# A change to a kernel

A Trainium2 kernel in raw Bass. Each change is traced through the code before it is run; then its result is given, and at the end why.

## The inputs

From the reference program:

~~~python
kernel_name = 'mk_decoder_preln_d4_seqx_r8_e8f1c8'
~~~

The reference program's inputs, by name, type and shape:

~~~text
x: float32 [4, 512, 128]
ctx_1024: float32 [4, 32, 128]
L0_attn_W_kv: float32 [128, 32]
L0_attn_g_kv: float32 [32]
L0_attn_W_kdec: float32 [32, 128]
L0_attn_W_vdec: float32 [32, 128]
L0_attn_W_q: float32 [128, 64]
L0_attn_W_qdec: float32 [64, 128]
L0_attn_W_krope: float32 [128, 512]
L0_attn_W_qrope: float32 [64, 512]
L0_attn_W_o: float32 [128, 128]
L0_xattn_Wq: float32 [128, 128]
L0_xattn_bq: float32 [128]
L0_xattn_Wk: float32 [128, 128]
L0_xattn_bk: float32 [128]
L0_xattn_Wv: float32 [128, 128]
L0_xattn_bv: float32 [128]
L0_xattn_Wo: float32 [128, 128]
L0_xattn_bo: float32 [128]
L0_ffn_rms_weight: float32 [128]
L0_ffn_gate_w: float32 [8, 128]
L0_ffn_w1: float32 [8, 448, 128]
L0_ffn_w2: float32 [8, 128, 448]
L0_ffn_w3: float32 [8, 448, 128]
L1_attn_Wq: float32 [128, 128]
L1_attn_Wk: float32 [128, 128]
L1_attn_Wv: float32 [128, 128]
L1_attn_Wo: float32 [128, 128]
L1_xattn_Wq: float32 [128, 128]
L1_xattn_bq: float32 [128]
L1_xattn_Wk: float32 [128, 128]
L1_xattn_bk: float32 [128]
L1_xattn_Wv: float32 [128, 128]
L1_xattn_bv: float32 [128]
L1_xattn_Wo: float32 [128, 128]
L1_xattn_bo: float32 [128]
L1_ffn_gate_w: float32 [128, 64]
L1_ffn_shared_gate_w: float32 [128, 1]
L1_ffn_shared_gate_up_w: float32 [128, 512]
L1_ffn_shared_down_w: float32 [256, 128]
L1_ffn_expert_gate_up_w: float32 [64, 128, 128]
L1_ffn_expert_down_w: float32 [64, 64, 128]
L2_attn_w_q: float32 [128, 128]
L2_attn_w_k: float32 [128, 128]
L2_attn_w_v: float32 [128, 128]
L2_attn_w_o: float32 [128, 128]
L2_attn_rel_emb: float32 [65, 8]
L2_ffn_gate_w: float32 [128, 8]
L2_ffn_gate_b: float32 [8]
L2_ffn_w1: float32 [8, 128, 512]
L2_ffn_b1: float32 [8, 512]
L2_ffn_w2: float32 [8, 512, 128]
L2_ffn_b2: float32 [8, 128]
L2_ffn_ws1: float32 [128, 512]
L2_ffn_bs1: float32 [512]
L2_ffn_ws2: float32 [512, 128]
L2_ffn_bs2: float32 [128]
L3_attn_wq: float32 [128, 64]
L3_attn_wk: float32 [128, 64]
L3_attn_wv: float32 [128, 64]
L3_attn_fcq_w: float32 [64, 1024]
L3_attn_fcq_b: float32 [1024]
L3_attn_fck_w: float32 [64, 1024]
L3_attn_fck_b: float32 [1024]
L3_attn_fcv_w: float32 [64, 1024]
L3_attn_fcv_b: float32 [1024]
L3_attn_fco_w: float32 [1024, 128]
L3_attn_fco_b: float32 [128]
L3_xattn_Wq: float32 [128, 128]
L3_xattn_bq: float32 [128]
L3_xattn_Wk: float32 [128, 128]
L3_xattn_bk: float32 [128]
L3_xattn_Wv: float32 [128, 128]
L3_xattn_bv: float32 [128]
L3_xattn_Wo: float32 [128, 128]
L3_xattn_bo: float32 [128]
L3_ffn_router_w: float32 [16, 128]
L3_ffn_bias: float32 [16]
L3_ffn_gate_w: float32 [16, 128, 128]
L3_ffn_up_w: float32 [16, 128, 128]
L3_ffn_down_w: float32 [16, 128, 128]
L3_ffn_sh_gate_w: float32 [128, 256]
L3_ffn_sh_up_w: float32 [128, 256]
L3_ffn_sh_down_w: float32 [256, 128]
~~~

## The kernel

This version passes the check below. Parts that the changes do not touch are left out, as marked.

~~~python
import numpy as np
import concourse.bass as bass
from concourse import mybir
from contextlib import ExitStack
F32 = mybir.dt.float32
BF16 = mybir.dt.bfloat16
F32R = mybir.dt.float32r
ALU = mybir.AluOpType
ACT = mybir.ActivationFunctionType
AX = mybir.AxisListType
B, S, D, H, M = 4, 512, 128, 16, 32
T = B * S
NC = 4
NEG = -1.0e30
class Pack:
    def __init__(self):
        self.at, self.n = {}, 0
    def add(self, name, rows, cols):
        self.at[name] = (self.n, rows, cols)
        self.n += cols
def layouts():
    L = [Pack() for _ in range(4)]
# ... lines 23 to 44 left out
    for name, r, c in (("wqk", 128, 128), ("wv", 128, 128), ("fqk", 128, 1024), ("fv", 128, 512),
# ... lines 46 to 48 left out
                       ("xbq", 128, 1), ("xbk", 128, 1), ("xbv", 1, 128), ("xbo", 128, 1),
                       ("gate", 128, 16), ("bias", 128, 16)):
        p.add(name, r, c)
# ... lines 52 to 58 stand in the diff
    c = {}
    i = np.arange(128)
    c["id"] = np.eye(128)
# ... lines 62 to 72 left out
            co[j * 16 + h, j, h] = 1
    c["corr"] = co.reshape(128, 256)
    for n in (4, 8, 16):
# ... lines 76 to 81 stand in the diff
    c["eps6"] = np.full((128, 1), 1e-6)
    return c
def stack_tables():
# ... lines 85 to 88 left out
        for part in range(2):
# ... lines 90 to 118 left out
def pack_inputs(a):
    L, C = layouts()
# ... lines 121 to 123 left out
        for name, (at, r, c) in p.at.items():
# ... lines 125 to 133 left out
    res = {}
# ... lines 135 to 153 left out
    E = a["L2_attn_rel_emb"]
# ... lines 155 to 197 left out
    up = np.concatenate([a["L2_ffn_w1"].transpose(1, 0, 2).reshape(128, 32, 128), a["L2_ffn_ws1"].reshape(128, 4, 128)], 1)
    dn = np.concatenate([a["L2_ffn_w2"].reshape(32, 128, 128), a["L2_ffn_ws2"].reshape(4, 128, 128)], 0).transpose(1, 0, 2)
    res["f2"] = np.stack([up, dn], 2).reshape(128, -1)
    g = np.concatenate([a["L3_ffn_gate_w"], a["L3_ffn_sh_gate_w"].reshape(128, 2, 128).transpose(1, 0, 2)], 0)
    u = np.concatenate([a["L3_ffn_up_w"], a["L3_ffn_sh_up_w"].reshape(128, 2, 128).transpose(1, 0, 2)], 0)
# ... lines 203 to 208 stand in the diff
    res["cmask"] = np.where(i[None, :] <= i[:, None], 0.0, NEG)
    return {k: np.ascontiguousarray(x, dtype=np.float32) for k, x in res.items()}
WK = 21760
class Signal:
    def __init__(self, sem, step=1):
        self.sem, self.step, self.n, self.at = sem, step, 0, {}
    def up(self, key):
        self.n += self.step
        assert self.at.get(key, self.n) == self.n, key
        self.at[key] = self.n
        return self.sem, self.step
    def same(self, key):
        self.at[key] = self.n
    def __getitem__(self, key):
        return self.sem, self.at.get(key, 0)
    def __contains__(self, key):
        return key in self.at
def either(key, *signals):
# ... lines 227 to 230 left out
class Unwritten:
    def then_inc(self, sem, n):
        return self
class Eng:
    def __init__(self, e):
        self.e, self.seen = e, {}
    def wait_ge(self, sem, v):
        if self.e is not None and self.seen.get(sem.name, 0) < v:
            self.e.wait_ge(sem, v)
            self.seen[sem.name] = v
    def matmul(self, o, l, r, start=True, stop=True):
        return self.e.matmul(o, l, r, start=start, stop=stop) if self.e else Unwritten()
    def transpose(self, o, i, identity):
        n = i.shape[0]
        return self.e.transpose(o, i, identity[0:n, 0:n]) if self.e else Unwritten()
    def activation(self, o, i, f, bias=0.0, scale=1.0, accum=None):
        if not self.e:
            return Unwritten()
        if accum is None:
            return self.e.activation(o, i, f, bias=bias, scale=scale)
        return self.e.activation(o, i, f, bias=bias, scale=scale, accum_out=accum)
    def tt(self, o, a, b, op):
        return self.e.tensor_tensor(o, a, b, op) if self.e else Unwritten()
    def ts(self, o, a, s1, op0, s2=None, op1=None):
# ... lines 255 to 259 left out
    def stt(self, o, a, s, b, op0, op1):
        return self.e.scalar_tensor_tensor(out=o, in0=a, scalar=s, in1=b, op0=op0, op1=op1) if self.e else Unwritten()
    def copy(self, o, i):
        return self.e.tensor_copy(o, i) if self.e else Unwritten()
    def reduce(self, o, i, op, neg=False):
        return self.e.tensor_reduce(o, i, AX.X, op, negate=neg) if self.e else Unwritten()
    def add_min(self, o, a, b, low, accum):
# ... lines 267 to 272 stand in the diff
        return self.e.memset(o, v) if self.e else Unwritten()
    def max8(self, o, i):
# ... lines 275 to 279 left out
    def dma_start(self, o, i):
        return self.e.dma_start(o, i) if self.e else Unwritten()
    def drain(self):
        return self.e.drain() if self.e else Unwritten()
class Slots:
    def __init__(self, items):
        self.items, self.taken, self.of, self.before = items, [], {}, {}
    def take(self, key):
        n = len(self.taken)
        self.of[key] = self.items[n % len(self.items)]
        self.before[key] = self.taken[n - len(self.items)] if n >= len(self.items) else None
        self.taken.append(key)
        return self.of[key]
    def __getitem__(self, key):
        return self.of[key]
class Banks(Slots):
    def __init__(self, items):
        super().__init__(items)
        self.last, self.out, self.turn, self.at = [None] * len(items), [False] * len(items), 0, {}
# ... lines 299 to 304 left out
        self.of[key], self.before[key], self.last[i], self.out[i] = self.items[i], self.last[i], key, True
# ... lines 306 to 315 left out
def view(ap, *dims):
    return bass.AP(ap.tensor, ap.offset, [list(ap.ap[0])] + [list(x) for x in dims])
def R(ap):
    return ap.bitcast(F32R)
def ch(c):
    return slice(c * 512, (c + 1) * 512)
def tile(c):
    return slice(c * 128, (c + 1) * 128)
class Stage:
    def __init__(self, tag):
        self.tag = tag
    def pe(self, e):
        pass
    def act(self, e):
        pass
    def dve(self, e):
        pass
    def pool(self, e):
        pass
    def sp(self, e):
        pass
class Kit:
    def __init__(self, nc, ins, ctx):
        self.nc, self.ins, self.ctx = nc, ins, ctx
        self.L, self.C = layouts()
        L = self.L
        self.signals = {}
        self.xT = self.sb("xT_sb", T)
        self.lnT = self.sb("lnT_sb", T)
# ... lines 345 to 348 left out
        self.fw = self.sb("fw_sb", self.FN)
# ... lines 350 to 356 left out
        self.banks = ctx.enter_context(nc.psum_tensor("ps", [128, 8 * 512], F32))
        self.ps = [self.banks[:, ch(i)] for i in range(8)]
        self.areas = 0
        self.summed = self.event("summed")
        self.exped = self.event("exped")
        self.made_a = self.event("made_a")
        self.maxed = self.event("maxed")
        self.made_v = self.event("made_v")
        self.made_g = self.event("made_g")
        self.ended = self.event("ended")
        self.weights = [self.event(f"w{i}", 16) for i in range(4)]
        self.ffn = [self.event(f"f{i}", 16) for i in range(4)]
    def event(self, name, step=1):
        s = self.signals[name] = Signal(self.ctx.enter_context(self.nc.semaphore("s_" + name)), step)
# ... lines 371 to 378 stand in the diff
    def wt(self, l, name, a=0, b=None):
        at, r, c = self.L[l].at[name]
        return self.wr[l % 2][0:r, at + a:at + (c if b is None else b)]
class Area:
    def __init__(self, k, *more, parts=0):
        n, k.areas = k.areas, k.areas + 1
        self.parts, self.np, self.nr = None, 0, parts
# ... lines 386 to 394 left out
    def part(self, cols):
        self.np += cols
        assert self.np <= self.nr, self.np
        return self.parts[:, self.np - cols:self.np]
    def skip(self, n):
        self.seg[0][1] = n
    def get(self, cols, rows=128):
# ... lines 402 to 406 left out
    def ring(self, n, cols, rows=128):
        return Slots([self.get(cols, rows) for _ in range(n)])
# ... lines 409 to 411 left out
    def __init__(self, k, tag):
        super().__init__(tag)
        self.k = k
        A = Area(k)
        self.xc, self.sq, self.r = A.get(T), A.get(T), A.get(16)
    def pe(self, e):
        k, t = self.k, self.tag
        for c in range(NC):
            e.matmul(k.ps[c][:, :], k.cst("mean"), k.xT[:, ch(c)]).then_inc(*k.summed.up((t, "mean", c)))
        self.roots_pe(e)
# ... lines 422 to 430 left out
                ins = e.matmul(k.ps[c][:, tile(i)], sq[:, tile(4 * c + i)], k.cst("id"))
# ... lines 432 to 460 left out
    def __init__(self, k, tag, hT, sq, r):
        Stage.__init__(self, tag)
        self.k, self.hT, self.sq, self.r = k, hT, sq, r
    def pe(self, e):
        self.roots_pe(e)
    def act(self, e):
        k, t = self.k, self.tag
        for c in range(NC):
            e.activation(self.sq[:, ch(c)], k.lnT[:, ch(c)], ACT.Square).then_inc(*k.made_a.up((t, "square", c)))
        self.roots_act(e, "eps6")
# ... lines 471 to 477 left out
class Cross(Stage):
    def __init__(self, k, tag, l, masked):
        super().__init__(tag)
        self.k, self.l, self.masked = k, l, masked
        A = Area(k)
        self.kT, self.c4, self.Kb, self.Vb = A.get(128), A.get(512), A.get(2048), A.get(2048)
        self.Q, self.P, self.PT = A.ring(2, 512), A.ring(6, 512), A.ring(3, 512)
        self.O, self.st = A.ring(2, 512), A.ring(6, 64)
        ps = k.ps
        self.Sb, self.Tb, self.Ob, self.Mb = Slots([ps[0], ps[1]]), Slots([ps[2], ps[3]]), Slots([ps[4], ps[5]]), Slots([ps[6], ps[7]])
# ... lines 488 to 547 left out
                    ins = e.transpose(self.Tb[i][:, tile(c)], self.P[i][:, tile(c)], k.cst("id"))
# ... lines 549 to 584 left out
    def dve(self, e):
# ... lines 586 to 595 left out
        for what, i in self.order:
            if what == "scores":
                X, P, s = self.Sb[i][:, :], self.P[i], self.st[i]
# ... lines 599 to 609 left out
            elif what == "weights":
                P, s = self.P[i], self.st[i]
# ... lines 612 to 631 left out
        A = Area(k)
        self.Q, self.kT, self.Kb, self.Vb = A.get(4 * 544), A.get(128), A.get(2048), A.get(2048)
        self.cr, self.P = A.get(2048), [A.get(520) for _ in range(2)]
# ... lines 635 to 637 left out
        self.Mb = [k.ps[6], k.ps[7]]
# ... lines 639 to 642 left out
        Mb = self.Mb
# ... lines 644 to 756 left out
    def __init__(self, k, tag):
        super().__init__(tag)
        self.k = k
        A = Area(k)
        self.a = [A.get(512, rows=32) for _ in range(2)]
# ... lines 762 to 768 left out
            e.matmul(k.ps[2 + b % 2][:, :], k.ctxF[:, tile(b)], self.a[b % 2]).then_inc(*k.summed.up((t, "output", b)))
# ... lines 770 to 775 left out
    def dve(self, e):
        k, t = self.k, self.tag
        for b in range(B):
            e.wait_ge(*k.summed[t, "output", b])
            e.tt(k.xT[:, ch(b)], k.xT[:, ch(b)], k.ps[2 + b % 2][:, :], ALU.add).then_inc(*k.made_v.up((t, "output", b)))
# ... lines 781 to 788 left out
    def sp(self, e):
        for raw, (name, _) in zip(self.raw, self.tabs):
            e.dma_start(raw, self.k.ins[name]).then_inc(*self.picks.up("all" if name == self.tabs[-1][0] else name))
    def pool(self, e):
        k, t = self.k, self.tag
        for raw, (name, to) in zip(self.raw, self.tabs):
            e.wait_ge(*self.picks["all"])
            e.copy(R(to), raw).then_inc(*k.made_g.up((t, name)))
class Attention(Stage):
    def __init__(self, k, tag, l, nJ, nR, by_query, causal, lag):
        super().__init__(tag)
        self.k, self.l, self.nJ, self.nR, self.by_query, self.causal, self.lag = k, l, nJ, nR, by_query, causal, lag
        self.order = []
        self.obias, self.rel = None, None
    def buffers(self, A):
        ps = self.k.ps
        self.Sb, self.Tb, self.Ob, self.Mb = Slots(ps[0:3]), Slots(ps[3:5]), Slots(ps[5:6]), Banks(ps[6:8])
        self.P, self.PT, self.O = A.ring(4, 512), A.ring(5 if self.causal else 6, 512), A.ring(2, 512)
        self.wide = A.get(512)
        self.mx, self.acc = A.ring(8, 1), A.ring(3, 32)
    shared = {"wide": "scaled", "output": "added"}
# ... lines 810 to 820 left out
        def step():
            for x in list(bg):
                if next(x, bg) is bg:
                    bg.remove(x)
# ... lines 825 to 841 left out
        for _ in self.prepare(0, 0):
# ... lines 843 to 912 left out
                    ins = e.transpose(self.Tb[i][:, tile(kt)], self.P[i][:, tile(kt)], k.cst("id"))
# ... lines 914 to 936 left out
                    ins = e.matmul(X[:, tile(c)], self.wide[:, tile(c)], k.cst("id"))
# ... lines 938 to 983 left out
        ins = e.activation(o, i, ACT.Copy) if made is k.made_a else e.copy(o, i)
# ... lines 985 to 989 left out
        before = None
# ... lines 991 to 1028 left out
    def pool(self, e):
        for what, i in self.order:
            self.prepare_pool(e, what, i)
# ... lines 1032 to 1038 left out
        self.shared = self.shared | {"turn": "turn read", "sine": "sine read", "value": "value", "stack": "stack read", "near": "near",
                                     "weights": "weights", "near values": "near values", "near output": "near output"}
        A = Area(k, (k.fw, 0, k.FN), (k.wr[1], 2560, k.WR[1]), parts=11264)
# ... lines 1042 to 1044 left out
        self.tmp, self.qf, self.kf = A.get(512), A.get(512), A.get(512)
# ... lines 1046 to 1112 left out
    def pool(self, e):
        self.rel.begin_pool(e)
        super().pool(e)
# ... lines 1116 to 1155 left out
        X = self.Mb["stack", i][:, :]
        ins = e.activation(o, X, ACT.Copy) if made is k.made_a else e.copy(o, X)
# ... lines 1158 to 1240 left out
        self.R, self.PS = A.get(512), A.ring(2, 512)
# ... lines 1242 to 1246 left out
        for _ in range(7):
# ... lines 1248 to 1254 left out
    def rows(self, d, u):
        return bass.AP(d.tensor, u * 32 * 1024, [[1024, 32], [1, 1024]])
# ... lines 1257 to 1305 left out
                ins = e.transpose(X[:, tile(c)], self.PS[i][:, tile(c)], k.cst("id"))
# ... lines 1307 to 1323 left out
        X = k.stages["attn2"].Mb[what, i]
# ... lines 1325 to 1339 left out
        before = (b, qt - 2) if qt > 1 else (b - 1, qt + 2)
# ... lines 1341 to 1385 left out
        before = (b, qt - 2) if qt > 1 else (b - 1, qt + 2)
# ... lines 1387 to 1399 left out
class Turned(Stage):
# ... lines 1401 to 1410 left out
    def buffers(self, A, nO=6, nW=6):
# ... lines 1412 to 1414 left out
        self.Ob, self.Mb = Slots([k.ps[6]]), Banks([k.ps[7]])
        self.P, self.O = A.ring(nW, 1024), A.ring(nO, 512)
        self.M = A.ring(2, 512)
        self.wide, self.inv = A.get(512), A.get(16)
    shared = {"turned": "inverse", "wide": "scaled", "output": "added"}
# ... lines 1420 to 1422 left out
        steps = 4 * nP
        units = [bg + (t, p) for bg in groups for t in range(4) for p in range(nP)]
        turned = lambda m: units[m][0:2] + (self.kts[units[m][2]], units[m][3])
# ... lines 1426 to 1491 left out
        for _ in range(self.rest):
# ... lines 1493 to 1571 left out
                    ins = e.transpose(X[:, tile(c)], self.wide[:, tile(c)], k.cst("id"))
# ... lines 1573 to 1623 left out
            ins = e.transpose(X[:, tile(c)], self.O[i][:, tile(c)], self.k.cst("id"))
# ... lines 1625 to 1631 left out
        X = self.maxima_bank(i)
# ... lines 1633 to 1635 left out
            ins = e.transpose(X[:, tile(c)], self.M[i][:, tile(c)], k.cst("id"))
# ... lines 1637 to 1673 left out
    def dve(self, e):
        k, t, at = self.k, self.tag, self.at
        self.clear_dve(e)
        before = None
        for what, i in self.order:
            if what == "both":
# ... lines 1680 to 1683 left out
                M = self.M[b, g]
# ... lines 1685 to 1740 left out
    shared = Turned.shared | {"maxima": "maxima"}
    at = 24
    def stacks(self, A, nK, nQ=2):
# ... lines 1744 to 1769 left out
    def rows(self, u, h):
        return slice(64 * u[3] + 32 * h, 64 * u[3] + 32 * h + 32)
# ... lines 1772 to 1781 left out
        X = self.pair["stack", i]
# ... lines 1783 to 1791 left out
        X = self.pair["stack", i]
# ... lines 1793 to 1811 left out
    shared = Eights.shared | {"value": "value"}
    def __init__(self, k):
        super().__init__(k, "attn1", 1, 4, 2, False)
        A = Area(k, (k.fw, 0, k.FN), parts=10768)
# ... lines 1816 to 1819 left out
        self.tmp, self.f = A.ring(2, 512), A.ring(2, 512)
# ... lines 1821 to 2087 left out
class Attention3(Turned):
    shared = {"turned": "scaled", "output": "added", "narrow": "narrow", "bias": "bias", "maxima": "maxima", "queries": "queries",
              "keys": "keys", "value": "value"}
    at = 0
# ... lines 2092 to 2282 left out
    def prepare_pool(self, e, what, i):
# ... lines 2284 to 2291 left out
        if kt == 1:
# ... lines 2293 to 2295 left out
            e.tt(s, self.P[b, g, 0, 0], self.P[v], ALU.add).then_inc(*k.made_g.up((t, "sum", (b, g, 0))))
            k.made_g.same((t, "sum", (b, g, 1)))
# ... lines 2298 to 2303 stand in the diff
        self.k, self.l, self.x, self.E, self.wT = k, l, x, E, wT
        self.Mb = [k.ps[6], k.ps[7]]
# ... lines 2306 to 2310 left out
    def v3(self, s):
        return view(s, [self.E, 16], [1, self.E])
    def b3(self, s):
        return view(s, [1, 16], [0, self.E])
# ... lines 2315 to 2320 left out
    def pe(self, e):
        k, t, E = self.k, self.tag, self.E
        gate = k.wt(self.l, "gate")
# ... lines 2324 to 2338 left out
    def middle_pe(self, e):
        pass
    def dve(self, e):
        k, t, E = self.k, self.tag, self.E
# ... lines 2343 to 2357 left out
    def act(self, e):
        self.exp_act(e)
# ... lines 2360 to 2371 left out
    def norm_dve(self, e, key=None):
        st = self.st
# ... lines 2374 to 2381 left out
class Routing0(Routing):
    def __init__(self, k, A1, x, wT):
        super().__init__(k, "route0", 0, A1, x, 8, wT)
        self.t1, self.t2 = A1.get(1024), A1.get(1024)
    def choose_dve(self, e):
        self.shift_dve(e)
        e.wait_ge(*self.k.exped[self.tag, "w"])
        self.rank_dve(e, self.sel, self.w, 8, 2, self.t1, self.t2)
        self.norm_dve(e, (self.tag, "weights"))
class Routing2(Routing):
    def __init__(self, k, A1, x, wT):
        super().__init__(k, "route2", 2, A1, x, 8, wT)
        self.t1, self.t2 = A1.get(1024), A1.get(1024)
        self.bias = k.wt(2, "gateb")
    def choose_dve(self, e):
        self.rank_dve(e, self.sel, self.lg, 8, 2, self.t1, self.t2)
        self.shift_dve(e)
# ... lines 2399 to 2410 stand in the diff
                r = self.Mb[h][:, (i - 8 * h) * 64:(i - 8 * h) * 64 + 64]
                for i2 in range(i + 1):
# ... lines 2413 to 2418 stand in the diff
        e.wait_ge(*k.exped[t, "w"])
        for i in range(16):
            self.step(e, e.max8(st[:, 32 + 8 * i:40 + 8 * i], self.w[:, i * E:i * E + E]))
        for i in range(16):
# ... lines 2423 to 2446 stand in the diff
        self.s, self.gs, self.gq, self.pm = A1.get(256), A1.get(64), A1.get(64), A1.get(64)
        self.t1, self.t2 = A1.get(4096), A1.get(4096)
    def act(self, e):
        k, t = self.k, self.tag
        e.wait_ge(*k.made_v[t, "logits"])
        e.activation(self.lg, self.lg, ACT.Sigmoid).then_inc(*k.exped.up((t, "w")))
    def choose_dve(self, e):
# ... lines 2454 to 2458 left out
        first = True
        for i in range(4):
            for j in range(i + 1, 4):
# ... lines 2462 to 2464 left out
                first = False
# ... lines 2466 to 2471 left out
        st = self.st
        self.step(e, e.tt(self.w, self.lg, self.sel, ALU.mult))
        self.step(e, e.reduce(st[:, 0:16], self.v3(self.w), ALU.add))
        self.step(e, e.ts(st[:, 0:16], st[:, 0:16], 1e-20, ALU.add))
        self.step(e, e.reciprocal(st[:, 16:32], st[:, 0:16]))
# ... lines 2477 to 2486 stand in the diff
        self.S, self.F = A.ring(4, 512), A.ring(3, 512)
        self.H, self.A = A.parting(3, 768), A.parting(4, 1024)
# ... lines 2489 to 2510 left out
    def three(self, e, o, u, i, hi, lo, start, stop):
        h = self.H[u]
        wh, wl = R(h[:, i * 128:i * 128 + 128]), R(h[:, 384 + i * 128:384 + i * 128 + 128])
# ... lines 2514 to 2516 left out
    def pe(self, e):
        k, t, n = self.k, self.tag, len(self.units)
        for what, u, c in self.order:
# ... lines 2520 to 2529 left out
            elif what == "down":
                a = self.A[uc]
                e.wait_ge(*k.made_v[t, "parts", uc])
                self.three(e, k.ps[c][:, :], u, self.w - 1, a[:, 0:512], a[:, 512:1024], u == 0, u == n - 1 and self.l != 2
                           ).then_inc(*k.summed.up((t, "down", u, c)))
        if self.l == 2:
            for c in range(NC):
                e.wait_ge(*k.made_v["route2", "rows", c])
                e.matmul(k.ps[c][:, :], k.wt(2, "b2"), self.wT[0:8, ch(c)], start=False).then_inc(*k.summed.up((t, "end", c)))
    def act(self, e):
        k, t = self.k, self.tag
        for what, u, c in self.order:
            uc = (u, c)
            if what == "part":
                e.wait_ge(*k.ffn[self.l]["in"])
# ... lines 2545 to 2551 stand in the diff
                    e.wait_ge(*k.made_v[t, "product", self.S.before[uc]])
                else:
                    e.wait_ge(*k.made_v[t, "parts", self.S.before[uc]])
                b = 0.0 if self.bias is None else k.wt(self.l, self.bias, u, u + 1)
                e.activation(self.S[uc], self.G[uc][:, :], self.fn, bias=b).then_inc(*k.made_a.up((t, "hidden", uc)))
            elif what == "parts":
# ... lines 2558 to 2562 left out
                else:
                    e.wait_ge(*k.made_a[t, "hidden", uc])
                if self.A.before[uc] is not None:
                    e.wait_ge(*k.summed[(t, "down") + self.A.before[uc]])
                e.activation(R(self.A[uc][:, 0:512]), f, ACT.Copy).then_inc(*k.made_a.up((t, "parts", uc)))
    def dve(self, e):
        k, t = self.k, self.tag
        for what, u, c in self.order:
            uc = (u, c)
# ... lines 2572 to 2578 stand in the diff
                    e.wait_ge(*k.made_g[t, "weighed", uc])
                else:
                    e.wait_ge(*k.made_a[t, "hidden", uc])
                e.wait_ge(*k.summed[t, "up", u, c])
                e.wait_ge(*k.made_v[t, "parts", self.F.before[uc]])
                e.tt(self.F[uc], self.S[uc], self.U[uc][:, :], ALU.mult).then_inc(*k.made_v.up((t, "product", uc)))
            elif what == "parts":
                f = (self.F if self.gated else self.S)[uc]
                e.wait_ge(*k.made_a[t, "parts", uc])
                e.tt(R(self.A[uc][:, 512:1024]), f, self.A[uc][:, 0:512], ALU.subtract).then_inc(*k.made_v.up((t, "parts", uc)))
        n = len(self.units)
        for c in range(NC):
# ... lines 2591 to 2597 left out
            if self.l == 0:
                e.wait_ge(*k.made_v[t, "output", c])
                e.tt(x, x, k.lnT[:, ch(c)], ALU.add).then_inc(*k.made_v.up((t, "sum", c)))
    def pool(self, e):
        k, t = self.k, self.tag
        for what, u, c in self.order:
            if what == "up" and self.units[u][0] is not None:
                e.wait_ge(*k.made_a[t, "hidden", (u, c)])
                e.wait_ge(*self.spread[self.W.taken.index(u) % 2][u])
                s = self.S[u, c]
# ... lines 2608 to 2616 stand in the diff
                e.wait_ge(*k.made_g[t, "weighed", (self.W.before[u], NC - 1)])
            c = 128 // len(rows)
            for i, r in enumerate(rows):
                e.dma_start(self.W[u][i * c:i * c + c, :], bass.AP(self.scr.tensor, r * T, [[0, c], [1, T]])
                            ).then_inc(*self.spread[n % 2].up(u if i == len(rows) - 1 else (u, i)))
class Parts(Stage):
    def __init__(self, k, X):
        super().__init__("parts" + X.tag)
        self.k, self.X = k, X
    def act(self, e):
        X = self.X
        for c in range(NC):
            e.activation(R(X.xh[:, ch(c)]), X.x[:, ch(c)], ACT.Copy).then_inc(*self.k.made_a.up((self.tag, c)))
    def dve(self, e):
        X = self.X
        for c in range(NC):
            e.wait_ge(*self.k.made_a[self.tag, c])
            e.tt(R(X.xl[:, ch(c)]), X.x[:, ch(c)], X.xh[:, ch(c)], ALU.subtract)
class Store(Stage):
    def __init__(self, k, routing, scr, stored):
# ... lines 2637 to 2654 stand in the diff
        before.append(RootMean(k, "root_mean", hT, sq, A1.get(16)))
        r = Routing0(k, A1, hT, wT)
        units = []
        for p in range(4):
# ... lines 2659 to 2668 stand in the diff
        r = Routing2(k, A1, k.lnT, wT)
        units = [([u // 4], 0) for u in range(32)] + [(None, 0)] * 4
        X = Experts(k, 2, A, k.lnT, units, scr, stored, ACT.Gelu, False, "b1")
        X.wT = wT
    else:
        wT = A1.get(T, 16)
        r = Routing3(k, A1, k.lnT, wT)
        units = [([e], 0) for e in range(16)] + [(None, 0)] * 2
# ... lines 2677 to 2681 left out
    def __init__(self, k):
        super().__init__("shared")
        self.k = k
    def dve(self, e):
        k = self.k
        for o, i in ((k.cmb, k.cm[:, :]), (k.idb, k.cst("id")), (k.trib, k.cst("tri")), (k.oneb, k.cst("ones"))):
            e.copy(o[:, :], i)
def build(nc, ins, out, dbg=None):
    ctx = ExitStack()
    k = Kit(nc, ins, ctx)
    stored = k.event("stored", 16)
# ... lines 2693 to 2696 left out
    parts = [[Shared(k), a0.picks, a0], [Norm(k, "norm_cross0"), Cross(k, "cross0", 0, True)], ffn_stages(k, 0),
# ... lines 2698 to 2721 left out
    def pe(e):
        through(e, lambda s, e: s.pe(e))
    def act(e):
        through(e, lambda s, e: s.act(e))
    def dve(e):
        through(e, lambda s, e: s.dve(e))
    def pool(e):
        through(e, lambda s, e: s.pool(e))
    def sp(e):
# ... lines 2731 to 2759 left out
    with nc.Block() as block:
        @block.tensor
        def _(e):
            pe(Eng(e))
        @block.scalar
        def _(e):
            act(Eng(e))
        @block.vector
        def _(e):
            dve(Eng(e))
        @block.gpsimd
        def _(e):
            pool(Eng(e))
        @block.sync
        def _(e):
# ... lines 2775 to 2787 left out
~~~

## The check

Each version is built for the chip and then run in the instruction-level simulator with its race detector on. The run must end, and the outputs must be finite and agree with the reference within bounds. A version can fail by a data race, a semaphore race, a deadlock, NaN or inf, wrong values, a read of memory that it has not written, or a refusal by the build. The simulator fills memory that was never written with NaN and refuses most reads of bytes that still belong to an earlier tile. The race detector takes semaphore waits and drains, with what follows from them, as order. Queue order serves between TensorE's matmuls and transposes, except in the row-tile case below; on another engine it does not order a compute instruction's write after an earlier compute instruction's read, whatever the distance. It also counts as data races, when nothing orders them, two engines on one PSUM bank and 32-partition quadrant, reads included; two matmuls from different row tiles of one tiling mode into one bank and quadrant; and two Pool instructions in which different Q7 cores both read or both write the same 16 partitions, the cores being counted from each operand's start partition. A wait on an engine's compute instruction covers its earlier compute instructions. Most reads of SBUF or PSUM bytes last written under another tensor's name are refused, padding included.

## Change 1, to the kernel above

~~~diff
--- before.py
+++ after.py
@@ -52,7 +52,7 @@
     C = Pack()
     for name, r, c in (("id", 128, 128), ("mean", 128, 128), ("tri", 128, 128), ("ones", 128, 128),
                        ("hmask", 128, 16), ("vmask", 128, 512), ("corr", 128, 256),
-                       ("lt4", 128, 16), ("lt8", 128, 64), ("lt16", 128, 256), ("vm2", 128, 128), ("jmask", 128, 4), ("mrow", 128, 1), ("eps5", 128, 1), ("eps6", 128, 1)):
+                       ("lt4", 128, 16), ("lt8", 128, 64), ("lt16", 128, 256), ("vm2", 128, 128), ("jmask", 128, 4), ("place", 128, 1), ("either", 128, 2), ("mrow", 128, 1), ("eps5", 128, 1), ("eps6", 128, 1)):
         C.add(name, r, c)
     return L, C
 def constants():
@@ -76,6 +76,8 @@
         k = np.arange(n)
         c[f"lt{n}"] = np.broadcast_to(((k[None, :] < k[:, None]) * 1.0).reshape(1, n * n), (128, n * n))
     c["vm2"] = (i[:, None] % 16 == i[None, :] // 8) * 1.0
+    c["place"] = (i % 64 + 1.0)[:, None]
+    c["either"] = (i[:, None] // 64 == np.arange(2)[None, :]) * 1.0
     c["jmask"] = (i[:, None] // 32 == np.arange(4)[None, :]) * 1.0
     c["mrow"] = ((i % 32 == 24) | (i % 32 == 25))[:, None] * 1.0
     c["eps5"] = np.full((128, 1), 1e-5)
@@ -203,6 +205,8 @@
     d = np.concatenate([a["L3_ffn_down_w"], a["L3_ffn_sh_down_w"].reshape(2, 128, 128)], 0)
     res["f3"] = np.stack([g, u, d], 0).transpose(2, 1, 0, 3).reshape(128, -1)
     res["nat"] = stack_tables()
+    code = np.arange(1, T + 1)
+    res["code"] = np.stack([code, 1 / code])
     res["xT"] = a["x"].reshape(T, D).T
     res["ctxF"] = a["ctx_1024"].transpose(1, 0, 2).reshape(M, B * D)
     res["ctxT"] = a["ctx_1024"].reshape(B * M, D).T
@@ -267,6 +271,14 @@
         if not self.e:
             return Unwritten()
         return self.e.tensor_tensor_reduce(o, a, b, 1.0, low, ALU.add, ALU.min, accum)
+    def match(self, o, a, s, b, accum):
+        if not self.e:
+            return Unwritten()
+        return self.e.scalar_tensor_tensor(out=o, in0=a, scalar=s, in1=b, op0=ALU.is_equal, op1=ALU.mult, accum_out=accum)
+    def gather(self, o, table, at):
+        if not self.e:
+            return Unwritten()
+        return self.e.indirect_dma_start(o, None, table, bass.IndirectOffsetOnAxis(at, 0))
     def reciprocal(self, o, i):
         return self.e.reciprocal(o, i) if self.e else Unwritten()
     def memset(self, o, v):
@@ -371,8 +383,8 @@
         return s
     def sb(self, name, cols, dt=F32, rows=128):
         return self.ctx.enter_context(self.nc.sbuf_tensor(name, [rows, cols], dt))
-    def dram(self, name, shape):
-        return self.nc.dram_tensor("scr_" + name, shape, F32).ap()
+    def dram(self, name, shape, dt=F32):
+        return self.nc.dram_tensor("scr_" + name, shape, dt).ap()
     def cst(self, name):
         at, r, c = self.C.at[name]
         return self.wc[0:r, at:at + c]
@@ -2298,6 +2310,206 @@
         else:
             e.wait_ge(*k.made_g[t, "sum", (b, g, kt - 1)])
             e.tt(s, s, self.P[v], ALU.add).then_inc(*k.made_g.up((t, "sum", (b, g, kt))))
+class Sparse(Stage):
+    N = 32
+    def __init__(self, k, tab, pos, stored):
+        super().__init__("sparse")
+        self.k, self.tab, self.pos, self.stored = k, tab, pos, stored
+        C, P = 5 * T, 768
+        A = Area(k, parts=C + 3 * P + 3 * 3 * 256)
+        ring = lambda n, cols: [A.part(cols) for _ in range(n)]
+        self.C, self.H = ring(5, T), ring(3, P)
+        self.X, self.F, self.Y = ring(3, 256), ring(3, 256), ring(3, 256)
+        self.inverse = A.get(T)
+        self.B = [self.inverse[:, 1024 * i:1024 * i + 1024].bitcast(BF16) for i in range(2)]
+        self.code = A.get(T)
+        self.G = [A.get(192) for _ in range(4)]
+        self.S, self.Z = [A.get(128) for _ in range(3)], [A.get(128) for _ in range(3)]
+        self.acc = [A.get(2) for _ in range(4)]
+        self.at = [A.get(1).bitcast(mybir.dt.uint32) for _ in range(4)]
+        self.w, self.ww = [A.get(1) for _ in range(4)], [A.get(2) for _ in range(4)]
+        self.tmp = A.get(1024)
+        self.coded = Each(k, "coded", ("in", "inverse"))
+        self.spread = [k.event(f"places{i}", 16) for i in range(2)]
+        self.fetched = [k.event(f"fetched{i}", 16) for i in range(4)]
+    def bank(self, a):
+        return self.k.ps[4 + a][:, 0:128]
+    def steps(self):
+        return range(self.N + 5)
+    def due(self, p):
+        return 0 <= p < self.N
+    def pe(self, e):
+        for n in self.steps():
+            if self.due(n - 2):
+                self.turn_pe(e, n - 2)
+            if self.due(n - 4):
+                self.add_pe(e, n - 4, 0)
+            if self.due(n - 3):
+                self.down_pe(e, n - 3)
+            if self.due(n - 2):
+                self.up_pe(e, n - 2)
+            if self.due(n - 4):
+                self.add_pe(e, n - 4, 1)
+    def turn_pe(self, e, p):
+        k, t = self.k, self.tag
+        e.wait_ge(*self.fetched[p % 4][p])
+        e.wait_ge(*k.made_v[t, "token parts", p - 1])
+        e.transpose(self.bank(0), self.G[p % 4][:, 0:128], k.cst("id")).then_inc(*k.summed.up((t, "turned", p)))
+    def three(self, e, o, ah, al, bh, bl):
+        e.matmul(o, ah, bh, stop=False)
+        e.matmul(o, ah, bl, start=False, stop=False)
+        return e.matmul(o, al, bh, start=False)
+    def weights(self, p, i):
+        h = self.H[p % 3]
+        return R(h[:, tile(i)]), R(h[:, 384 + i * 128:512 + i * 128])
+    def up_pe(self, e, p):
+        k, t = self.k, self.tag
+        x = self.X[p % 3]
+        e.wait_ge(*k.made_g[t, "weights", p])
+        e.wait_ge(*k.made_v[t, "token parts", p])
+        e.wait_ge(*k.made_a[t, "gate", p - 1, 1])
+        for i, name in enumerate(("gate", "up")):
+            if i:
+                e.wait_ge(*k.made_v[t, "hidden", p - 1])
+            wh, wl = self.weights(p, i)
+            self.three(e, self.bank(1 + i), wh, wl, R(x[:, 0:128]), R(x[:, 128:256])).then_inc(*k.summed.up((t, name, p)))
+    def down_pe(self, e, p):
+        k, t = self.k, self.tag
+        f = self.F[p % 3]
+        wh, wl = self.weights(p, 2)
+        e.wait_ge(*k.made_v[t, "hidden parts", p])
+        e.wait_ge(*k.made_v[t, "output parts", p - 1])
+        self.three(e, self.bank(3), R(f[:, 0:128]), R(f[:, 128:256]), wh, wl).then_inc(*k.summed.up((t, "down", p)))
+    def add_pe(self, e, p, i):
+        k, t = self.k, self.tag
+        e.wait_ge(*k.made_v[t, "output parts", p])
+        for c in range(NC):
+            ins = e.matmul(k.ps[c][:, :], R(self.Y[p % 3][:, tile(i)]), R(self.C[p % 5][:, ch(c)]),
+                           start=p == 0 and i == 0, stop=p == self.N - 1 and i == 1)
+        ins.then_inc(*k.summed.up((t, "added", p, i)))
+    def act(self, e):
+        k, t = self.k, self.tag
+        for n in self.steps():
+            if self.due(n - 3):
+                p = n - 3
+                e.wait_ge(*k.made_v[t, "hidden", p])
+                e.wait_ge(*k.summed[t, "down", p - 3])
+                e.activation(R(self.F[p % 3][:, 0:128]), self.Z[p % 3], ACT.Copy).then_inc(*k.made_a.up((t, "hidden parts", p)))
+            if self.due(n - 2):
+                p = n - 2
+                e.wait_ge(*k.summed[t, "turned", p])
+                e.wait_ge(*k.summed[t, "up", p - 3])
+                e.activation(R(self.X[p % 3][:, 0:128]), self.bank(0), ACT.Copy).then_inc(*k.made_a.up((t, "token parts", p)))
+            if self.due(n - 1):
+                p = n - 1
+                e.wait_ge(*k.ffn[1]["in"])
+                e.wait_ge(*k.summed[t, "down", p - 3])
+                e.activation(R(self.H[p % 3][:, 0:384]), k.fw[:, p * 384:p * 384 + 384], ACT.Copy
+                             ).then_inc(*k.made_a.up((t, "weights", p)))
+            if self.due(n - 3):
+                p = n - 3
+                e.wait_ge(*k.summed[t, "down", p])
+                e.wait_ge(*k.made_g[t, "weight", p])
+                e.wait_ge(*k.summed[t, "added", p - 3, 1])
+                e.activation(R(self.Y[p % 3][:, 0:128]), self.bank(3), ACT.Copy, scale=self.w[p % 4]
+                             ).then_inc(*k.made_a.up((t, "output parts", p)))
+            if self.due(n - 2):
+                p = n - 2
+                e.wait_ge(*k.summed[t, "gate", p])
+                e.wait_ge(*k.made_v[t, "hidden", p - 3])
+                e.wait_ge(*k.made_v[t, "apart", p % 3])
+                for h in range(2):
+                    r = slice(64 * h, 64 * h + 64)
+                    e.activation(self.S[p % 3][r, r], self.bank(1)[r, r], ACT.Silu).then_inc(*k.made_a.up((t, "gate", p, h)))
+    def match_dve(self, e, p, h):
+        k, t = self.k, self.tag
+        e.wait_ge(*self.spread[p % 2][p])
+        e.wait_ge(*self.coded["in"])
+        e.wait_ge(*k.summed[t, "added", p - 5, 1])
+        c = slice(1024 * h, 1024 * h + 1024)
+        e.match(R(self.C[p % 5][:, c]), self.B[p % 2][:, c], k.cst("place"), self.code[:, c], self.acc[p % 4][:, h:h + 1]
+                ).then_inc(*k.made_v.up((t, "matched", p, h)))
+    def dve(self, e):
+        k, t = self.k, self.tag
+        for i in range(3):
+            e.memset(self.S[i], 0.0).then_inc(*k.made_v.up((t, "apart", i)))
+        for n in self.steps():
+            if self.due(n - 2):
+                p = n - 2
+                x = self.X[p % 3]
+                e.wait_ge(*k.made_a[t, "token parts", p])
+                e.tt(R(x[:, 128:256]), self.bank(0), x[:, 0:128], ALU.subtract).then_inc(*k.made_v.up((t, "token parts", p)))
+            if self.due(n - 3):
+                p = n - 3
+                f = self.F[p % 3]
+                e.wait_ge(*k.made_a[t, "hidden parts", p])
+                e.tt(R(f[:, 128:256]), self.Z[p % 3], f[:, 0:128], ALU.subtract).then_inc(*k.made_v.up((t, "hidden parts", p)))
+            if self.due(n):
+                self.match_dve(e, n, 0)
+            if self.due(n - 3):
+                p = n - 3
+                y = self.Y[p % 3]
+                e.wait_ge(*k.made_a[t, "output parts", p])
+                e.stt(R(y[:, 128:256]), self.bank(3), self.w[p % 4], y[:, 0:128], ALU.mult, ALU.subtract
+                      ).then_inc(*k.made_v.up((t, "output parts", p)))
+            if self.due(n):
+                self.match_dve(e, n, 1)
+                e.wait_ge(*k.made_v[t, "matched", n, 1])
+                e.wait_ge(*self.fetched[n % 4][n - 4])
+                a = self.acc[n % 4]
+                e.tt(self.at[n % 4], a[:, 0:1], a[:, 1:2], ALU.add).then_inc(*k.made_v.up((t, "token", n)))
+            if self.due(n - 2):
+                p = n - 2
+                e.wait_ge(*k.summed[t, "up", p])
+                e.wait_ge(*k.made_a[t, "gate", p, 1])
+                e.wait_ge(*k.made_a[t, "hidden parts", p - 3])
+                e.tt(self.Z[p % 3], self.S[p % 3], self.bank(2), ALU.mult).then_inc(*k.made_v.up((t, "hidden", p)))
+        e.wait_ge(*k.summed[t, "added", self.N - 1, 1])
+        e.wait_ge(*self.coded["inverse"])
+        for c in range(NC):
+            x, y = k.xT[:, ch(c)], self.tmp[:, ch(c % 2)]
+            e.wait_ge(*k.made_v[t, "sum", c - 2])
+            e.tt(y, k.ps[c][:, :], self.inverse[:, ch(c)], ALU.mult).then_inc(*k.made_v.up((t, "divided", c)))
+            e.wait_ge(*k.made_v[t, "divided", c])
+            e.tt(x, x, y, ALU.add).then_inc(*k.made_v.up((t, "sum", c)))
+    def pool(self, e):
+        k, t = self.k, self.tag
+        for n in self.steps():
+            if self.due(n - 1):
+                p = n - 1
+                h = self.H[p % 3]
+                e.wait_ge(*k.made_a[t, "weights", p])
+                e.tt(R(h[:, 384:768]), k.fw[:, p * 384:p * 384 + 384], h[:, 0:384], ALU.subtract
+                     ).then_inc(*k.made_g.up((t, "weights", p)))
+            if self.due(n - 2):
+                p = n - 2
+                g, w = self.G[p % 4], self.w[p % 4]
+                e.wait_ge(*self.fetched[p % 4][p])
+                e.wait_ge(*k.made_v[t, "output parts", p - 4])
+                e.tt(self.ww[p % 4], g[:, 128 + 2 * p:130 + 2 * p], k.cst("either"), ALU.mult).then_inc(*k.made_g.up((t, "half weight", p)))
+                e.wait_ge(*k.made_g[t, "half weight", p])
+                e.tt(w, self.ww[p % 4][:, 0:1], self.ww[p % 4][:, 1:2], ALU.add).then_inc(*k.made_g.up((t, "weight", p)))
+            if self.due(n):
+                e.wait_ge(*self.stored["none"])
+                e.wait_ge(*self.stored["table"])
+                e.wait_ge(*self.stored["weights"])
+                e.wait_ge(*k.made_v[t, "token", n])
+                e.wait_ge(*k.summed[t, "turned", n - 4])
+                e.wait_ge(*k.made_g[t, "weight", n - 4])
+                e.gather(self.G[n % 4], self.tab, self.at[n % 4]).then_inc(*self.fetched[n % 4].up(n))
+    def sp(self, e):
+        k, t = self.k, self.tag
+        code = k.ins["code"]
+        e.dma_start(self.code, bass.AP(code.tensor, 0, [[0, 128], [1, T]])).then_inc(*self.coded.up("in"))
+        e.wait_ge(*self.stored["places"])
+        for p in range(self.N):
+            if p > 1:
+                e.wait_ge(*k.made_v[t, "matched", p - 2, 1])
+            for h in range(2):
+                e.dma_start(self.B[p % 2][64 * h:64 * h + 64, :], bass.AP(self.pos.tensor, (2 * p + h) * T, [[0, 64], [1, T]])
+                            ).then_inc(*self.spread[p % 2].up(p if h else (p, 0)))
+        e.wait_ge(*k.made_v[t, "matched", self.N - 1, 1])
+        e.dma_start(self.inverse, bass.AP(code.tensor, T, [[0, 128], [1, T]])).then_inc(*self.coded.up("inverse"))
 class Routing(Stage):
     def __init__(self, k, tag, l, A1, x, E, wT):
         super().__init__(tag)
@@ -2399,12 +2611,25 @@
         e.wait_ge(*self.k.exped[self.tag, "w"])
         self.norm_dve(e, (self.tag, "weights"))
 class Routing1(Routing):
-    def __init__(self, k, A1, x, wT, sg):
-        super().__init__(k, "route1", 1, A1, x, 64, wT)
-        self.er, self.sg = A1.get(1024), sg
+    def __init__(self, k, A1, places, sg):
+        super().__init__(k, "route1", 1, A1, k.lnT, 64, None)
+        self.er, self.sg, self.places = A1.get(1024), sg, places
         self.mbf = A1.get(512).bitcast(BF16)
-    def middle_pe(self, e):
-        k, t = self.k, self.tag
+        self.rows, self.none = A1.get(16 * 192), A1.get(192, 1)
+    def pe(self, e):
+        k, t, E = self.k, self.tag, self.E
+        gate = k.wt(1, "gate")
+        for n in range(2):
+            for i in range(8):
+                ins = e.matmul(self.Mb[n][:, i * E:i * E + E], k.lnT[:, tile(8 * n + i)], gate)
+            ins.then_inc(*k.summed.up((t, "logits", n)))
+        for c in range(NC):
+            for i in range(4):
+                ins = e.transpose(k.ps[c][:, tile(i)], k.lnT[:, tile(4 * c + i)], k.cst("id"))
+            ins.then_inc(*k.summed.up((t, "tokens", c)))
+        for c in range(NC):
+            e.wait_ge(*k.made_a[t, "shared", c - 2])
+            e.matmul(k.ps[4 + c % 2][0:1, :], k.wt(1, "sgate"), k.lnT[:, ch(c)]).then_inc(*k.summed.up((t, "shared", c)))
         e.wait_ge(*k.made_v[t, "mask"])
         for h in range(2):
             for i in range(8 * h, 8 * h + 8):
@@ -2413,6 +2638,12 @@
                     ins = e.matmul(r, k.oneb[:, :] if i2 < i else k.trib[:, :], self.mbf[:, i2 * 64:i2 * 64 + 64],
                                    start=i2 == 0, stop=i2 == i)
             ins.then_inc(*k.summed.up((t, "places", h)))
+        for c in range(NC):
+            e.wait_ge(*k.made_a[t, "tokens", c])
+            e.wait_ge(*k.made_v[t, "taken", c // 2])
+            for i in range(4):
+                ins = e.transpose(k.ps[c][0:64, tile(i)], self.er[:, (4 * c + i) * E:(4 * c + i) * E + E], k.cst("id"))
+            ins.then_inc(*k.summed.up((t, "rows", c)))
     def choose_dve(self, e):
         k, t, st, E = self.k, self.tag, self.st, 64
         self.shift_dve(e)
@@ -2423,24 +2654,65 @@
             self.step(e, e.match_replace(self.er[:, i * E:i * E + E], st[:, 32 + 8 * i:40 + 8 * i], self.w[:, i * E:i * E + E], -1.0))
         self.step(e, e.tt(self.sel, self.er, self.w, ALU.not_equal))
         self.step(e, e.copy(self.mbf, self.sel), (t, "mask"))
-        self.norm_dve(e)
         for h in range(2):
+            c = ch(h)
             e.wait_ge(*k.summed[t, "places", h])
-            self.step(e, e.ts(self.sel[:, h * 512:h * 512 + 512], self.Mb[h][:, :], 64.5, ALU.is_lt))
-        self.step(e, e.tt(self.w, self.w, self.sel, ALU.mult), (t, "weights"))
-    def pe(self, e):
-        super().pe(e)
+            self.step(e, e.stt(self.lg[:, c], self.Mb[h][:, :], 64.5, self.sel[:, c], ALU.is_lt, ALU.mult))
+            self.step(e, e.tt(self.er[:, c], self.lg[:, c], self.Mb[h][:, :], ALU.mult), (t, "taken", h))
+        self.step(e, e.tt(self.w, self.w, self.sel, ALU.mult))
+        self.step(e, e.reduce(st[:, 16:32], self.v3(self.w), ALU.add))
+        self.step(e, e.reciprocal(st[:, 16:32], st[:, 16:32]))
+        self.step(e, e.tt(view(self.rows[:, 128:], [192, 16], [1, E]), self.v3(self.w), self.b3(st[:, 16:32]), ALU.mult),
+                  (t, "weights"))
+    def dve(self, e):
+        k, t, E = self.k, self.tag, self.E
+        self.steps = 0
+        for n in range(2):
+            e.wait_ge(*k.summed[t, "logits", n])
+            self.step(e, e.copy(self.lg[:, ch(n)], self.Mb[n][:, :]), (t, "logits", n))
+        self.choose_dve(e)
+    def act(self, e):
         k, t = self.k, self.tag
         for c in range(NC):
-            e.wait_ge(*k.made_v[t, "rows", 2 + c % 2])
-            e.wait_ge(*k.made_a[t, "shared", c - 2])
-            e.matmul(self.Mb[c % 2][0:1, :], k.wt(1, "sgate"), k.lnT[:, ch(c)]).then_inc(*k.summed.up((t, "shared", c)))
-    def act(self, e):
+            e.wait_ge(*k.summed[t, "tokens", c])
+            e.activation(view(self.rows[:, 768 * c:], [192, 4], [1, 128]), view(k.ps[c][:, :], [128, 4], [1, 128]), ACT.Copy
+                         ).then_inc(*k.made_a.up((t, "tokens", c)))
         self.exp_act(e)
-        k, t = self.k, self.tag
         for c in range(NC):
             e.wait_ge(*k.summed[t, "shared", c])
-            e.activation(self.sg[:, ch(c)], self.Mb[c % 2][0:1, :], ACT.Sigmoid).then_inc(*k.made_a.up((t, "shared", c)))
+            e.activation(self.sg[:, ch(c)], k.ps[4 + c % 2][0:1, :], ACT.Sigmoid).then_inc(*k.made_a.up((t, "shared", c)))
+        for c in range(NC):
+            e.wait_ge(*k.summed[t, "rows", c])
+            e.activation(self.places[:, ch(c)], k.ps[c][0:64, :], ACT.Copy).then_inc(*k.made_a.up((t, "rows", c)))
+    def pool(self, e):
+        e.memset(self.none, 0.0).then_inc(*self.k.made_g.up((self.tag, "no token")))
+class Each:
+    def __init__(self, k, tag, names):
+        self.of = {n: k.event(f"{tag}_{n}", 16) for n in names}
+    def up(self, name):
+        return self.of[name].up(name)
+    def __getitem__(self, name):
+        return self.of[name][name]
+class Store1(Stage):
+    def __init__(self, k, r, scr, pos, tab, stored):
+        super().__init__("route1s")
+        self.k, self.r, self.scr, self.pos, self.tab, self.stored = k, r, scr, pos, tab, stored
+    def act(self, e):
+        e.wait_ge(*self.stored["places"])
+        e.wait_ge(*self.stored["weights"])
+    def sp(self, e):
+        k, r, t = self.k, self.r, self.r.tag
+        rows = lambda a, n: bass.AP(self.tab.tensor, 192 + a, [[192, 128], [192 * 128, 16], [1, n]])
+        e.wait_ge(*k.made_a[t, "tokens", NC - 1])
+        e.wait_ge(*k.made_g[t, "no token"])
+        e.dma_start(self.tab[0:1, :], r.none).then_inc(*self.stored.up("none"))
+        e.dma_start(rows(0, 128), view(r.rows, [192, 16], [1, 128])).then_inc(*self.stored.up("table"))
+        e.wait_ge(*k.made_a[t, "shared", NC - 1])
+        e.dma_start(self.scr[64:65, :], r.sg).then_inc(*self.stored.up("shared"))
+        e.wait_ge(*k.made_a[t, "rows", NC - 1])
+        e.dma_start(self.pos[:, :], r.places).then_inc(*self.stored.up("places"))
+        e.wait_ge(*k.made_v[t, "weights"])
+        e.dma_start(rows(128, 64), view(r.rows[:, 128:], [192, 16], [1, 64])).then_inc(*self.stored.up("weights"))
 class Routing3(Routing):
     def __init__(self, k, A1, x, wT):
         super().__init__(k, "route3", 3, A1, x, 16, wT)
@@ -2477,10 +2749,11 @@
         self.step(e, e.tt(self.v3(self.w), self.v3(self.w), self.b3(st[:, 16:32]), ALU.mult))
         self.step(e, e.ts(self.w, self.w, 2.5, ALU.mult), (t, "weights"))
 class Experts(Stage):
-    def __init__(self, k, l, A, x, units, scr, stored, fn, gated, bias=None):
+    def __init__(self, k, l, A, x, units, scr, stored, fn, gated, bias=None, first=0):
         super().__init__(f"experts{l}")
         self.k, self.l, self.x, self.units, self.scr, self.stored = k, l, x, units, scr, stored
         self.fn, self.gated, self.bias = fn, gated, bias
+        self.first = first
         self.w = 3 if gated else 2
         self.W = A.ring(2, T)
         self.spread = [k.event(f"spread{l}_{i}", 16) for i in range(2)]
@@ -2545,7 +2818,7 @@
                 if self.H.before[u] is not None:
                     e.wait_ge(*k.summed[t, "down", self.H.before[u], NC - 1])
                 m = self.w * 128
-                e.activation(R(self.H[u][:, 0:m]), k.fw[:, u * m:u * m + m], ACT.Copy).then_inc(*k.made_a.up((t, "part", u)))
+                e.activation(R(self.H[u][:, 0:m]), k.fw[:, (self.first + u) * m:(self.first + u) * m + m], ACT.Copy).then_inc(*k.made_a.up((t, "part", u)))
             elif what == "up":
                 e.wait_ge(*k.summed[t, "gate", u, c])
                 if self.gated:
@@ -2572,7 +2845,7 @@
             if what == "part":
                 m = self.w * 128
                 e.wait_ge(*k.made_a[t, "part", u])
-                e.tt(R(self.H[u][:, 384:384 + m]), k.fw[:, u * m:u * m + m], self.H[u][:, 0:m], ALU.subtract
+                e.tt(R(self.H[u][:, 384:384 + m]), k.fw[:, (self.first + u) * m:(self.first + u) * m + m], self.H[u][:, 0:m], ALU.subtract
                      ).then_inc(*k.made_v.up((t, "part", u)))
             elif what == "up" and self.gated:
                 if self.units[u][0] is not None:
@@ -2608,9 +2881,7 @@
                 e.tt(s, s, self.W[u][:, ch(c)], ALU.mult).then_inc(*k.made_g.up((t, "weighed", (u, c))))
     def sp(self, e):
         k, t = self.k, self.tag
-        e.wait_ge(*self.stored["rows"])
-        if self.l == 1:
-            e.wait_ge(*self.stored["shared"])
+        e.wait_ge(*self.stored["shared" if self.l == 1 else "rows"])
         for n, u in enumerate(self.W.taken):
             rows = self.units[u][0]
             if self.W.before[u] is not None:
@@ -2637,18 +2908,15 @@
         super().__init__(routing.tag + "s")
         self.k, self.routing, self.scr, self.stored = k, routing, scr, stored
     def act(self, e):
-        e.wait_ge(*self.stored["shared" if self.routing.l == 1 else "rows"])
+        e.wait_ge(*self.stored["rows"])
     def sp(self, e):
         k, r = self.k, self.routing
         r.store_sp(e, self.scr, self.stored, r.E)
-        if r.l == 1:
-            e.wait_ge(*k.made_a[r.tag, "shared", NC - 1])
-            e.dma_start(self.scr[64:65, :], r.sg).then_inc(*self.stored.up("shared"))
 def ffn_stages(k, l):
     EPARTS = 2 * T + 3 * 768 + 4 * 1024
     before = [Norm(k, f"norm_ffn{l}")]
     A, A1 = Area(k, parts=EPARTS), Area(k, parts=0 if l == 3 else EPARTS)
-    stored = k.event(f"stored{l}", 16)
+    stored = Each(k, "stored1", ("none", "table", "shared", "places", "weights")) if l == 1 else k.event(f"stored{l}", 16)
     scr = k.dram(f"w{l}", [65 if l == 1 else 16, T])
     if l == 0:
         hT, sq, wT = A1.get(T), A1.get(T), A1.get(T, 8)
@@ -2659,10 +2927,11 @@
             units += [([2 * p], 0)] * 3 + [([2 * p, 2 * p + 1], 0)] + [([2 * p + 1], 0)] * 3
         X = Experts(k, 0, A, hT, units, scr, stored, ACT.Silu, True)
     elif l == 1:
-        wT, sg = A1.get(T, 64), A1.get(T, 1)
-        r = Routing1(k, A1, k.lnT, wT, sg)
-        units = [([2 * p, 2 * p + 1], 0) for p in range(32)] + [([64], 0)] * 2
-        X = Experts(k, 1, A, k.lnT, units, scr, stored, ACT.Silu, True)
+        places, sg = A1.get(T // 2, 64).bitcast(BF16), A1.get(T, 1)
+        tab, pos = k.dram("table", [T + 1, 192]), k.dram("places", [64, T], BF16)
+        r = Routing1(k, A1, places, sg)
+        X = Experts(k, 1, A, k.lnT, [([64], 0)] * 2, scr, stored, ACT.Silu, True, first=32)
+        return before + [Parts(k, X), r, Store1(k, r, scr, pos, tab, stored), X, Sparse(k, tab, pos, stored)]
     elif l == 2:
         wT = A.get(T, 8)
         A1.skip(T)
~~~

### Trace

**Step 1. The hunks in order.**
- `layouts` and `constants` gain `place` [128,1] and `either` [128,2].
- `pack_inputs` gains `code` [2,2048].
- `Eng` gains `match` (`scalar_tensor_tensor` with `accum_out`) and `gather` (an indirect DMA on Pool).
- `dram` takes a dtype.
- `Sparse` is new. It uses work area, parts, ps[0..7], `coded_*`, `places0/1` and `fetched0..3`.
- `Routing1` has new `pe`, `dve`, `act` and `pool`, plus buffers `rows` and `none`. Its banks are ps[0..3] for tokens and rows, ps[4..5] for the shared gate, ps[6..7] for logits and places.
- `Each` gives one semaphore per name. `Store1` issues five stores.
- `Experts` gets `first`, and its `sp` waits on `stored["shared"]` alone for l=1.
- `Store` loses its l=1 branch. `ffn_stages` for l=1 returns `before` (the Norm stage), then Parts, route1, Store1, Experts, Sparse.

**Step 2. Constants and code arithmetic.** Place values run from 1 to 64, exact in bf16. `er` is the kept mask times the inclusive count, so 0 means not taken. `match` gives code where equal, at most one hit per slot. Codes up to 2048 need 12 significant bits at most. `acc` sums to the token code, and index 0 selects the zero row `none`. The table has 2049 rows, so index 2048 is in bounds. The final product with 1/code undoes the factor. The values agree.

**Step 3. Table layout.** `rows` holds token 128i+p at column 192i. The DRAM pattern starts at 192 with steps 192, 192*128, 1, which puts it at row 1+128i+p. Weights sit at 128..191, and p=31 reads 190:192. Both fit.

**Step 4. Routing1 banks.** Tokens go to ps[c]. The `rows` transposes wait on `made_a tokens c` and `taken c//2`; c=3 reads `er` columns 768..1023, the second half, as required. Shared c=2 waits on `made_a shared 0`, which follows `exp_act`, which needs only logits and DVE work. No cycle appears. `exp_act` itself is left out.

**Step 5. Sparse PE, first, middle and last trips.** n=2: turn 0 waits on `fetched[0][0]`; up 0 waits on weights and token parts. n=10: turn 8, add 6, down 7, up 8. Down 7 needs hidden parts 7, whose Z came from DVE step 9. n=35: add 31 follows output parts 31 from n=34. Each of banks 4..7 is rewritten after its last reader: `token parts p-1`, `gate p-1`, `hidden p-1`, `output parts p-1`. On banks 4 and 7 DVE waits for ACT, so those reads never meet.

**Step 6. Could the engines wait in a ring?** Pool step n needs token n (DVE step n) and turned n-4. DVE step n needs output parts n-3 from ACT, which needs weight n-3 (Pool step n-1) and down n-3 (PE step n). Down n-3 needs hidden parts n-3, issued earlier on DVE and ACT. No edge returns to Pool step n.

**Step 7. Small buffers.** `acc[n%4]` is rewritten four steps after its read, with `matched n-1,1` waited on between. Z[p%3] is read by DVE at step p and rewritten at p+2. For p=31 the read at n=31 precedes the `matched 31,1` wait. `w` waits on output parts p-4. C waits on `added p-5`. B waits on `matched p-2,1`, and its two DMAs are waited on at the full sum of 32. These close.

**Step 8. Space.** Sparse parts are 10240+2304+2304 = 14848. Gets are 2048+2048+768+768+8+4+4+8+1024 = 6680. The sum is 21528 columns against `WK = 21760`, if that is the area size. A1 comes to 10496+1024+2048+3072+st+1024+512+3072+192 = 21440+st, counting lg, w and sel as 1024 each. The `Area` and `Routing` lines are left out; st needs at least 160, and no overflow is shown.

**Step 9. Which areas overlap?** `A1.skip(T)` after `wT = A.get(T, 8)` for l=2 indicates that A and A1 begin on the same bytes. Then `W` (2 x 2048) lies over `places` (0..1023) and `sg` (1024..3071). Old order: Experts' `sp` waited on `rows` and `shared` before writing W, so both DMA reads of wT and sg had landed. New order: the store of `r.places` is issued, then the weights store, and then only `stored["shared"]` is waited on before `e.dma_start(self.W[u]...`.

**Step 10. Does a stage barrier hold SP?** `def sp(e)` has its body left out, unlike the one-line `through` calls of the others. `Store1.sp` waits on `tokens`, then `shared`, `rows` and `weights` in production order, although route1 is an earlier stage. Such waits have a purpose only if SP runs ahead of the stages. `Store1.act` waits on places and weights to carry them into the compute engines' barrier, which does not hold SP if it runs free. Under that reading, W[0] can be written while the places DMA still reads. The Trainium skill's DMA page says that two DMAs through one engine or queue are not ordered and that the completion semaphore is the ordering available.

**Step 11. Sparse's first DMA.** `e.dma_start(self.code, ...)` has no wait before it. `code` is the second get of 2048. With gets at the base it falls on W[1], just loaded and not yet read by Pool's `weighed`. With parts at the base it starts at 16896 and overlaps the Experts rings, which end at 18176. W has two slots and two units, so `W.before` is None and SP passes Experts without waiting on compute. A free SP therefore overwrites live Experts data with nothing ordering the two.

**Step 12. And if SP is held at stages?** `stored["table"]` and `stored["none"]` are waited on only in `Sparse.pool`. `r.rows` lies at about 7840..10912 of A1's gets. Sparse's larger parts, or its shifted gets, reach those bytes: C[0] by DVE, or code by DMA and S by DVE's memset. `Store1.act` waits on weights, a different DMA and semaphore. Both transfers span 128 partitions, hence 16 engines, and the strongly ordered increment may cover the earlier one on the chip; whether the detector grants that is not shown. This is a second, weaker place of the same kind.

**Step 13. Operand legality.** `match` reads SBUF operands starting at partition 0 and takes an fp32 scalar. `gather` is an indirect DMA from Pool, which is where such DMAs belong. ACT reads PSUM quadrants [64h, 64h+64) with matching starts. Pool touches no PSUM. How `accum_out` combines is taken as a sum; the Trainium skill does not settle it.

**Step 14. Weighing.** The arithmetic and the compute pipeline hold. The exposed places are SP's writes to W and `code` over bytes still in use, and after them the unawaited `table` store. They rest on hidden lines for the area layout and SP's loop, but the printed waits point to a free-running SP. The expected first failure is a data race.

Verdict before the run: it fails with a data race (chance of passing: 42 in 100).

### Result

The version passed the check. It also gave the right result on a Trainium2 chip.

## Why change 1 passed

A near version failed with a data race:

~~~text
RaceCondition: Serialization hazard (Pool instruction with Q7 core 4 reading SBUF partitions 64-79 then Pool instruction with Q7 core 0 reading SBUF partitions 64-79): the earlier instruction completes at semaphore $145 >= 16 and engine Pool has only waited for $145 >= 0 when the current instruction issues; two Q7 cores both reading, or both writing, the same 16 SBUF partitions at the same time can corrupt data and hang the Pool engine (seen on trn2 hardware). Make the Pool engine wait for the earlier instruction's completion before it issues the current one.
Earlier instruction:
[cut]
~~~

From that version to this one:

~~~diff
--- before.py
+++ after.py
@@ -53,5 +53,5 @@
     for name, r, c in (("id", 128, 128), ("mean", 128, 128), ("tri", 128, 128), ("ones", 128, 128),
                        ("hmask", 128, 16), ("vmask", 128, 512), ("corr", 128, 256),
-                       ("lt4", 128, 16), ("lt8", 128, 64), ("lt16", 128, 256), ("vm2", 128, 128), ("jmask", 128, 4), ("place", 128, 1), ("mrow", 128, 1), ("eps5", 128, 1), ("eps6", 128, 1)):
+                       ("lt4", 128, 16), ("lt8", 128, 64), ("lt16", 128, 256), ("vm2", 128, 128), ("jmask", 128, 4), ("place", 128, 1), ("either", 128, 2), ("mrow", 128, 1), ("eps5", 128, 1), ("eps6", 128, 1)):
         C.add(name, r, c)
     return L, C
@@ -78,4 +78,5 @@
     c["vm2"] = (i[:, None] % 16 == i[None, :] // 8) * 1.0
     c["place"] = (i % 64 + 1.0)[:, None]
+    c["either"] = (i[:, None] // 64 == np.arange(2)[None, :]) * 1.0
     c["jmask"] = (i[:, None] // 32 == np.arange(4)[None, :]) * 1.0
     c["mrow"] = ((i % 32 == 24) | (i % 32 == 25))[:, None] * 1.0
@@ -2327,5 +2328,5 @@
         self.acc = [A.get(2) for _ in range(4)]
         self.at = [A.get(1).bitcast(mybir.dt.uint32) for _ in range(4)]
-        self.w = [A.get(1) for _ in range(4)]
+        self.w, self.ww = [A.get(1) for _ in range(4)], [A.get(2) for _ in range(4)]
         self.tmp = A.get(1024)
         self.coded = Each(k, "coded", ("in", "inverse"))
@@ -2486,9 +2487,7 @@
                 e.wait_ge(*self.fetched[p % 4][p])
                 e.wait_ge(*k.made_v[t, "output parts", p - 4])
-                e.wait_ge(*k.made_g[t, "weights", min(p + 1, self.N - 1)])
-                e.copy(w[0:64, :], g[0:64, 128 + 2 * p:129 + 2 * p]).then_inc(*k.made_g.up((t, "half weight", p)))
+                e.tt(self.ww[p % 4], g[:, 128 + 2 * p:130 + 2 * p], k.cst("either"), ALU.mult).then_inc(*k.made_g.up((t, "half weight", p)))
                 e.wait_ge(*k.made_g[t, "half weight", p])
-                e.copy(w[64:128, :], g[64:128, 129 + 2 * p:130 + 2 * p]).then_inc(*k.made_g.up((t, "weight", p)))
-                e.wait_ge(*k.made_g[t, "weight", p])
+                e.tt(w, self.ww[p % 4][:, 0:1], self.ww[p % 4][:, 1:2], ALU.add).then_inc(*k.made_g.up((t, "weight", p)))
             if self.due(n):
                 e.wait_ge(*self.stored["none"])
~~~

The easiest place to break is the weight selection in `Sparse.pool`, beside gathers still in flight. The near version picked each half with a partition slice: `e.copy(w[64:128, :], g[64:128, 129 + 2 * p:130 + 2 * p])`. The rule comes from the message and the check: Q7 cores are counted from the operand's start partition, and two cores may not both read the same 16 partitions unordered. A slice starting at 64 puts core 0 on partitions 64-79, which belong to core 4 in an operand starting at 0.

The message's earlier instruction is cut. It completes at `$145 >= 16`, on a semaphore on which Pool has waited only for 0. `made_g` steps by 1 and Pool had waited on it, while `fetched` steps by 16. So the earlier instruction is likely a gather not yet awaited, for instance gather 1 at n=2, where Pool has awaited only `fetched[0]`. The near version's waits on `made_g` ordered compute instructions but not that gather.

The passing version multiplies both columns by `k.cst("either")` over all 128 partitions and adds them into `w`. Every operand starts at partition 0, so each core stays on its own 16 partitions, and the extra `weights` and `weight` waits can go. The wait on `half weight` still orders the read of `ww`.

The trace in hindsight. No step visited the Q7 core rule. Step 13 checked Pool only for PSUM and for where an indirect DMA belongs. The full-height `e.tt(self.ww[p % 4], ...)` and the constant `either` show how that risk is avoided.

The wrong forecast came from steps 9 to 11. Step 10 said the waits in `Store1.sp` "have a purpose only if SP runs ahead of the stages". That does not follow, and it was joined to an assumed area overlap. The simulator found no race, so those assumptions do not hold together. The printed `Store1.act`, waiting on `places` and `weights`, fits stages that hold what follows; step 10 noticed this and set it aside.

Step 12's open place has a closing argument for the chip in the DMA page: a strongly ordered increment lands after every earlier write from that SDMA engine, and both stores spread over the same 16 engines. The table store has then finished reading once `weights` is complete. The sums in step 8 recount correctly.

To carry over. When Pool instructions are added beside gathers in flight, compare the start partition of every operand: a slice read from partition 64 moves core 0 onto core 4's partitions, which the gather reads too, and needs a wait on the gather's own semaphore or an explicit drain. Do not turn a redundant-looking wait into proof that a queue runs free.
